# A change to a kernel

A Trainium2 kernel in Tile for eight cores. Each change is traced through the code before it is run; then its result is given, and at the end why.

## The inputs

From the reference program:

~~~python
kernel_name = 'mk_conv_seq_d2_conv_nchw512_101b3e'
~~~

The reference program's inputs, by name, type and shape, before any split over the cores:

~~~text
x: bfloat16 [8, 512, 32, 32]
L0_conv_gn_w: bfloat16 [512]
L0_conv_gn_b: bfloat16 [512]
L0_conv_qkv_w: bfloat16 [1536, 512]
L0_conv_qkv_b: bfloat16 [1536]
L0_conv_proj_w: bfloat16 [512, 512]
L0_conv_proj_b: bfloat16 [512]
L1_conv_wq: bfloat16 [512, 512]
L1_conv_wk: bfloat16 [512, 512]
L1_conv_wv: bfloat16 [512, 512]
L1_conv_wo: bfloat16 [512, 512]
L1_conv_ln_w: bfloat16 [512]
L1_conv_ln_b: bfloat16 [512]
~~~

## The kernel

This version passes the check below. Lines that stand in the diff are not repeated here, as marked.

~~~python
import numpy as np
from concourse import mybir, bass
from concourse.masks import make_identity
from concourse.libnrt import PhysicalAddress, get_dma_mask_from_physical, logical_to_physical_core_id
from concourse.kernels.custom_comms.operand import DstId, remote_transfer
BF = mybir.dt.bfloat16
F32 = mybir.dt.float32
FH = mybir.dt.float16
U8 = mybir.dt.uint8
AF = mybir.ActivationFunctionType
ALU = mybir.AluOpType
ET = mybir.EngineType
AX = mybir.AxisListType
PSUM = bass.MemoryType.PSUM
EPS = 1e-5
NPB = 8
def input_shard_spec():
    return {"x": (("core_a", "core_b", "hbm"), None, None, None)}
def attention_order(tasks):
    S_COST, AV_COST, EXP = 0.265, 0.275, 0.925
    t_pe, act_free = 0.0, 0.0
    exp_end, av_end, group_free = {}, {}, {}
    fill_free = [0.0, 0.0]
    order, us, ua = [], 0, 0
    pending = list(tasks)
    done_at = {}
    while us < 64 or ua < 64 or pending:
        cands = []
        if us < 64:
            need = [k for k in tasks if k["deadline"] <= us and k["name"] not in done_at]
            if need:
                ready_s = None
            else:
                ready_s = max([exp_end.get(us - 2, 0.0)] + [done_at[k["name"]] for k in tasks if k["deadline"] == us])
                if us - NPB >= 0 and us - NPB not in av_end:
                    ready_s = None
            if ready_s is not None:
                cands.append((ready_s, 0, "S"))
        if ua < us and ua in exp_end:
            p, jt = ua // 16, ua % 8
            vname = ("v", p, jt // 4)
            if vname in done_at:
                r = max(exp_end[ua] + 0.1, done_at[vname])
                if jt == 0:
                    r = max(r, group_free.get(ua // 8 - 1, 0.0))
                cands.append((r, 1, "A"))
        for k in pending:
            if k["after"] is not None and k["after"] not in group_free:
                continue
            if any(d not in done_at for d in k.get("deps", ())):
                continue
            r = fill_free[0]
            if k["after"] is not None:
                r = max(r, group_free[k["after"]])
            for d in k.get("deps", ()):
                r = max(r, done_at[d])
            urgent = k["deadline"] - us <= 3
            cands.append((r, -1 if urgent else 2, k))
            break
        now = [c for c in cands if c[0] <= t_pe + 1e-9]
        if now:
            c = min(now, key=lambda c: c[1])
        else:
            c = min(cands, key=lambda c: (c[0], c[1]))
            t_pe = max(t_pe, c[0])
        if c[2] == "S":
            t_pe += S_COST
            s = max(t_pe + 0.15, act_free)
            act_free = exp_end[us] = s + EXP
            order.append(("S", us))
            us += 1
        elif c[2] == "A":
            t_pe += AV_COST
            av_end[ua] = t_pe
            if ua % 8 == 7:
                group_free[ua // 8] = t_pe + 1.1
            order.append(("A", ua))
            ua += 1
        else:
            k = c[2]
            t_pe += k["cost"]
            pending.remove(k)
            done_at[k["name"]] = t_pe + 1.0
            fill_free = [fill_free[1], t_pe + 0.9]
            order.append(("F", k["name"]))
    return order
def kernel(tc, ins, outs):
    nc = tc.nc
    out = outs[0]
    x = ins["x"][0].rearrange("c h w -> c (h w)")
    qkv_w, proj_w = ins["L0_conv_qkv_w"], ins["L0_conv_proj_w"]
# ... lines 92 to 101 stand in the diff
        ident = cp.tile([128, 128], BF, name="ident")
# ... lines 103 to 122 stand in the diff
        xTb = cp.tile([128, 8, 512], F32, name="xTb")
        attT = cp.tile([128, 4, 1024], FH, name="attT")
        x1Tb = cp.tile([128, 8, 512], BF, name="x1Tb")
        x1b = cp.tile([128, 4, 1024], BF, name="x1b")
        imp = cp.tile([128, 8], F32, name="imp")
        impc = cp.tile([128, 8], F32, name="impc")
# ... lines 129 to 138 stand in the diff
        pp = ap_es.enter_context(tc.tile_pool(name="pbuf", bufs=NPB))
        atp = ap_es.enter_context(tc.tile_pool(name="attb", bufs=2))
        x_sb = ap.tile([128, 4, 1024], BF, name="x_sb")
        xT = ap.tile([128, 8, 512], BF, name="xT")
        h_sb = ap.tile([128, 4, 1024], FH, name="h_sb")
        wqkvT = ap.tile([128, 4, 1536], BF, name="wqkvT")
        QT = ap.tile([128, 4, 1024], FH, name="QT")
        KT = ap.tile([128, 4, 1024], FH, name="KT")
        vaug = ap.tile([128, 8, 8, 65], FH, name="vaug")
# ... lines 148 to 213 stand in the diff
                for k in range(4):
                    nc.tensor.matmul(ps[:], lhsT=wqkvT[:, k, base + p * 128:base + (p + 1) * 128],
                                     rhs=h_sb[:, k, hf * 512:(hf + 1) * 512], start=(k == 0), stop=(k == 3))
                if kind == "q":
                    nc.vector.tensor_scalar(out=QT[:, p, hf * 512:(hf + 1) * 512], in0=ps[:], scalar1=col(2, p), scalar2=None, op0=ALU.add)
                else:
                    nc.vector.tensor_copy(out=KT[:, p, hf * 512:(hf + 1) * 512], in_=ps[:])
            def v_task(p, g):
                ps = fill()
                for j in range(4):
                    jt = 4 * g + j
# ... lines 225 to 232 stand in the diff
                s = sps.tile([128, 2, 512], F32, tag="s", name="s")
                for a in range(2):
                    nc.tensor.matmul(s[:, a, :], lhsT=KT[64 * a:64 * a + 64, p, jt * 128:(jt + 1) * 128],
                                     rhs=QT[64 * a:64 * a + 64, p, hf * 512:(hf + 1) * 512], start=True, stop=True)
                pt = pp.tile([128, 2, 512], FH, tag="pt", name="pt")
                nc.scalar.activation(pt[:], s[:], AF.Exp, scale=0.125)
                pts[u] = pt
            def a_task(u):
                p, hf, jt = u // 16, (u // 8) % 2, u % 8
                if jt == 0:
                    accs[u // 8] = [aps.tile([128, 4, 128], F32, tag=f"acc{a}", name=f"acc{a}") for a in range(2)]
                acc, pt = accs[u // 8], pts[u]
                for a in range(2):
                    for it in range(4):
                        nc.tensor.matmul(acc[a][:, it, 0:65], lhsT=pt[:, a, it * 128:(it + 1) * 128],
                                         rhs=vaug[:, jt, 2 * p + a, :], start=(jt == 0 and it == 0), stop=(jt == 7 and it == 3))
                if jt == 7:
                    att = atp.tile([128, 4, 2, 64], FH, tag="att", name="att")
                    for a in range(2):
                        lc = lall[:, (u // 8) * 8 + a * 4:(u // 8) * 8 + a * 4 + 4]
                        nc.vector.tensor_copy(out=lc, in_=acc[a][:, :, 64])
                        rl = atp.tile([128, 4], F32, tag=f"rl{a}", name=f"rl{a}")
                        nc.vector.reciprocal(out=rl[:], in_=lc)
# ... lines 256 to 280 stand in the diff
                    nc.tensor.matmul(ps[:], lhsT=attT[:, k, t * 128:(t + 1) * 128], rhs=wprojT[:, k, :], start=(k == 0), stop=(k == 3))
                nc.vector.tensor_tensor(out=xTb[:, t, :], in0=ps[:], in1=xTb[:, t, :], op=ALU.add)
                nc.gpsimd.tensor_copy(out=x1Tb[:, t, :], in_=xTb[:, t, :])
            tasks, fns = [], {}
            def add(name, cost, fn, deadline=1000, after=None, deps=()):
                tasks.append(dict(name=name, cost=cost, deadline=deadline, after=after, deps=deps))
                fns[name] = fn
            def add_qk(kind, p, hf, dl):
# ... lines 289 to 310 stand in the diff
                    if kind == "S":
# ... lines 312 to 341 stand in the diff
        P = lp.tile([128, 2, 256], BF, name="P")
# ... lines 343 to 378 stand in the diff
                ot, hf = chunks[c]
                ps = chp.tile([128, 512], F32, tag="ch", name="ch")
                for k in range(4):
                    nc.tensor.matmul(ps[:], lhsT=wovT[:, k, ot * 128:(ot + 1) * 128], rhs=x1b[:, k, hf * 512:(hf + 1) * 512],
                                     start=(k == 0), stop=False)
                chps[c] = ps
            def chunk_fin(c):
                ot, hf = chunks[c]
                ps = chps[c]
                for s in range(2):
# ... lines 389 to 485 stand in the diff
                        nc.tensor.matmul(ps[:], lhsT=PT[:, j, i * 128:(i + 1) * 128], rhs=vo[:, j, :], start=(j == 0), stop=(j == 1))
# ... lines 487 to 493 stand in the diff
                for arm in tc.SwitchCoreId([ET.Pool], n=256):
                    rnk = arm.logical % 8
                    dst = logical_to_physical_core_id(arm.logical - rnk, arm.node_id_4, trn_type="TRN2")
                    pa = PhysicalAddress.from_phys(dst)
                    if rnk == 0:
                        cc.wait_entry_barrier(synchronizes=[b[:] for b in big])
                        continue
                    m = get_dma_mask_from_physical(arm.pa.phys, dst)
                    es_ = [e for e in range(16) if m >> e & 1][:8]
                    for c, (ot, hf) in enumerate(chunks):
                        cc.remote_dma_fused([remote_transfer(
                            dst_ids=[DstId(rid=pa.rid, pnc=pa.pnc)], dma_engine_mask=sum(1 << e for e in es_),
                            remote_sem=cc.sems[c].sem, src=yb[:, ot, hf * 512:(hf + 1) * 512], dst=big[c][:, rnk - 1, :])])
                with tc.If(pid == 0):
                    of = out.rearrange("b c h w -> c b (h w)")
                    for c, (ot, hf) in enumerate(chunks):
                        rows, cols = slice(ot * 128, (ot + 1) * 128), slice(hf * 512, (hf + 1) * 512)
                        nc.sync.dma_start(out=of[rows, 0, cols], in_=yb[:, ot, cols])
                        cc.wait_inc(cc.sems[c], 56, acquire=[big[c][:]])
                        nc.sync.dma_start(out=of[rows, 1:8, cols], in_=big[c][:])
~~~

## The check

Each version is built for the chip and then run in the instruction-level simulator with its race detector on. The run must end, and the outputs must be finite and agree with the reference within bounds. A version can fail by a data race, a semaphore race, a deadlock, NaN or inf, wrong values, a read of memory that it has not written, or a refusal by the build. The simulator fills memory that was never written with NaN and refuses most reads of bytes that still belong to an earlier tile. Tile gives a tile its slot at its first write; tiles of one tag take their slots in the order in which the code first writes them, while other ready work may be reordered; a deadlock over slots is found when the kernel is built. The race detector takes semaphore waits and drains, with what follows from them, as order. Queue order serves between TensorE's matmuls and transposes, except in the row-tile case below; on another engine it does not order a compute instruction's write after an earlier compute instruction's read, whatever the distance. It also counts as data races, when nothing orders them, two engines on one PSUM bank and 32-partition quadrant, reads included; two matmuls from different row tiles of one tiling mode into one bank and quadrant; and two Pool instructions in which different Q7 cores both read or both write the same 16 partitions, the cores being counted from each operand's start partition. A wait on an engine's compute instruction covers its earlier compute instructions. Most reads of SBUF or PSUM bytes last written under another tensor's name are refused, padding included.

## Change 1, to the kernel above

~~~diff
--- before.py
+++ after.py
@@ -92,10 +92,10 @@
     wq, wk, wv, wo = (ins["L1_conv_" + n] for n in ("wq", "wk", "wv", "wo"))
     pid = nc.partition_id()
     gmat = np.kron(np.eye(8), np.ones((16, 16)) / 16.0).astype(np.float32)
-    tri = (np.triu(np.ones((128, 128)), 1) * 1e-30).astype(np.float32)
-    gmat_d = nc.inline_tensor(gmat, name="gmat_tab")
-    tri_d = nc.inline_tensor(tri, name="tri_tab")
-    iota_d = nc.inline_tensor(np.tile(np.arange(256, dtype=np.float32), (128, 1)), name="iota_tab")
+    trin = (np.tril(np.ones((128, 128)), -1) * -1e-30).astype(np.float32)
+    rconst = np.tile(128.0 * (7 - np.arange(8)), (128, 1)).astype(np.float32)
+    tabs = np.concatenate([gmat, trin, rconst, np.tile(np.arange(256), (128, 1))], axis=1).astype(np.float32)
+    tabs_d = nc.inline_tensor(tabs, name="tabs_tab")
     from contextlib import ExitStack
     with ExitStack() as es:
         cp = es.enter_context(tc.tile_pool(name="const", bufs=1))
@@ -103,20 +103,24 @@
         identh = cp.tile([128, 128], FH, name="identh")
         identf = cp.tile([128, 128], F32, name="identf")
         onesf = cp.tile([128, 128], F32, name="onesf")
-        onesb = cp.tile([128, 128], BF, name="onesb")
-        G = cp.tile([128, 128], F32, name="G")
-        tri_t = cp.tile([128, 128], F32, name="tri_t")
-        iotaf = cp.tile([128, 256], F32, name="iotaf")
+        onesb = cp.tile([128, 1], BF, name="onesb")
+        nones = cp.tile([128, 1], BF, name="nones")
+        tabs_t = cp.tile([128, 520], F32, name="tabs_t")
+        G, trin_t, rconst_t, iotaf = tabs_t[:, 0:128], tabs_t[:, 128:256], tabs_t[:, 256:264], tabs_t[:, 264:520]
         iota = cp.tile([128, 256], BF, name="iota")
-        mhalf = cp.tile([128, 4], F32, name="mhalf")
+        epsc = cp.tile([128, 2], F32, name="epsc")
+        dum = cp.tile([128, 2], F32, name="dum")
         vrows = cp.tile([32, 128], BF, name="vrows")
-        vec = cp.tile([128, 32], F32, name="vec")
-        bvb = cp.tile([128, 4, 128], BF, name="bvb")
-        pbrow = cp.tile([1, 512], BF, name="pbrow")
-        cb = cp.tile([128, 512], F32, name="cb")
+        vec = cp.tile([128, 24], F32, name="vec")
+        bvr = cp.tile([128, 512], BF, name="bvr")
+        pbr = cp.tile([128, 512], BF, name="pbr")
+        lnb_b = cp.tile([128, 4, 128], BF, name="lnb_b")
         wprojT = cp.tile([128, 4, 512], BF, name="wprojT")
         wqT = cp.tile([128, 4, 512], BF, name="wqT")
         wkT = cp.tile([128, 4, 512], BF, name="wkT")
+        wqc = cp.tile([128, 4, 512], FH, name="wqc")
+        wkc = cp.tile([128, 4, 512], FH, name="wkc")
+        wmean = cp.tile([128, 8], F32, name="wmean")
         woT = cp.tile([128, 4, 512], BF, name="woT")
         wvn = cp.tile([128, 4, 512], BF, name="wvn")
         wovT = cp.tile([128, 4, 512], BF, name="wovT")
@@ -129,10 +133,11 @@
         impm = cp.tile([128, 8], U8, name="impm")
         junk = cp.tile([128, 512], BF, name="junk")
         imprs = cp.tile([128, 1024], F32, name="imprs")
-        dg = cp.tile([128, 8, 128], F32, name="dg")
-        C = cp.tile([128, 8, 1024], BF, name="C")
+        D = [cp.tile([128, max(t, 1) * 128], BF, name=f"D{t}") for t in range(8)]
+        own = cp.tile([128, 8], F32, name="own")
+        dia = cp.tile([128, 8], F32, name="dia")
         lall = cp.tile([128, 64], F32, name="lall")
-        GNW, GNB, QB, VB, LNW, LNB = (lambda k: (lambda t: vec[:, k * 4 + t:k * 4 + t + 1]))(0), None, None, None, None, None
+        dgp = es.enter_context(tc.tile_pool(name="dgp", bufs=2))
         col = lambda k, t: vec[:, k * 4 + t:k * 4 + t + 1]
         ap_es = ExitStack()
         ap = ap_es.enter_context(tc.tile_pool(name="attn", bufs=1))
@@ -148,66 +153,87 @@
         stat = ap.tile([128, 4, 2], F32, name="stat")
         gst = ap.tile([128, 4, 2], F32, name="gst")
         bs = ap.tile([128, 4, 2, 6], F32, name="bs")
-        ag = ap.tile([128, 4, 2], F32, name="ag")
         gv = ap.tile([128, 4], F32, name="gv")
         ga = ap.tile([128, 4], F32, name="ga")
         gb = ap.tile([128, 4], F32, name="gb")
         junk0 = ap.tile([128, 1024], BF, name="junk0")
         for t in range(4):
-            nc.scalar.dma_start(out=x_sb[:, t, :], in_=x[t * 128:(t + 1) * 128, :])
+            nc.sync.dma_start(out=x_sb[:, t, :], in_=x[t * 128:(t + 1) * 128, :])
         for g in (1, 0, 2):
             nc.sync.dma_start(out=wqkvT[:, :, g * 512:g * 512 + 128], in_=qkv_w[g * 512:g * 512 + 128, :], transpose=True)
+        nc.vector.memset(dum[:], 1.0)
+        nc.vector.memset(x1Tb[:, 0, :], 0.0)
+        nc.scalar.activation(dum[:, 1:2], dum[:, 0:1], AF.Sqrt)
         for k, (name, lo) in enumerate((("L0_conv_gn_w", 0), ("L0_conv_gn_b", 0), ("L0_conv_qkv_b", 0),
                                         ("L0_conv_qkv_b", 1024), ("L1_conv_ln_w", 0), ("L1_conv_ln_b", 0))):
+            if k == 3:
+                continue
             nc.gpsimd.dma_start(out=vrows[4 * k:4 * k + 4, :], in_=ins[name][lo:lo + 512].rearrange("(t p) -> t p", p=128))
-        nc.gpsimd.dma_start(out=G[:], in_=gmat_d[:, :])
-        nc.gpsimd.dma_start(out=pbrow[:], in_=ins["L0_conv_proj_b"][:].rearrange("(a o) -> a o", a=1))
-        nc.gpsimd.dma_start(out=tri_t[:], in_=tri_d[:, :])
-        nc.gpsimd.dma_start(out=iotaf[:], in_=iota_d[:, :])
+            if k == 0:
+                nc.gpsimd.dma_start(out=tabs_t[:], in_=tabs_d[:, :])
+        make_identity(nc, ident[:])
+        row = lambda n, lo: ins[n][lo:lo + 512].partition_broadcast(128)
+        nc.gpsimd.dma_start(out=vrows[12:16, :], in_=ins["L0_conv_qkv_b"][1024:1536].rearrange("(t p) -> t p", p=128))
+        nc.gpsimd.dma_start(out=bvr[:], in_=row("L0_conv_qkv_b", 1024))
+        nc.gpsimd.dma_start(out=pbr[:], in_=row("L0_conv_proj_b", 0))
         nc.gpsimd.dma_start(out=wvn[:], in_=wv[:, :].rearrange("(t p) c -> p t c", p=128))
         for g in (1, 0, 2):
             nc.sync.dma_start(out=wqkvT[:, :, g * 512 + 128:(g + 1) * 512], in_=qkv_w[g * 512 + 128:(g + 1) * 512, :], transpose=True)
         nc.sync.dma_start(out=xT[:], in_=x, transpose=True)
-        for dst, src in ((wprojT, proj_w), (woT, wo), (wkT, wk), (wqT, wq)):
+        for dst, src in ((wprojT, proj_w), (wkT, wk), (wqT, wq), (woT, wo)):
             nc.sync.dma_start(out=dst[:], in_=src[:, :], transpose=True)
-        make_identity(nc, ident[:])
+        nc.gpsimd.memset(vaug[:, :, :, 64:65], 1.0)
+        make_identity(nc, identh[:])
         make_identity(nc, identf[:])
-        make_identity(nc, identh[:])
         nc.gpsimd.memset(onesf[:], 1.0)
         nc.gpsimd.memset(onesb[:], 1.0)
-        nc.gpsimd.memset(mhalf[:], -0.5)
-        nc.gpsimd.memset(vaug[:, :, :, 64:65], 1.0)
+        nc.gpsimd.memset(nones[:], -1.0)
+        nc.gpsimd.memset(epsc[:, 0:1], EPS)
+        nc.gpsimd.memset(epsc[:, 1:2], 512 * EPS)
         nc.gpsimd.memset(impc[:], 0.0)
+        nc.gpsimd.memset(own[:], 0.0)
+        nc.gpsimd.tensor_copy(out=iota[:], in_=iotaf)
+        for t in range(8):
+            nc.gpsimd.tensor_tensor(out=xTb[:, t, :], in0=xT[:, t, :], in1=pbr[:], op=ALU.add)
         with ExitStack() as pes:
             sps = pes.enter_context(tc.tile_pool(name="s_ps", bufs=2, space=PSUM))
             aps = pes.enter_context(tc.tile_pool(name="a_ps", bufs=1, space=PSUM))
             fps = pes.enter_context(tc.tile_pool(name="f_ps", bufs=2, space=PSUM))
             fill = lambda: fps.tile([128, 512], F32, tag="f", name="fill")
             filb = lambda: fps.tile([128, 512], BF, tag="f", name="fillb")
-            vps = filb()
-            nc.tensor.transpose(vps[:, 0:24], vrows[0:24, :], ident[0:24, 0:24])
-            nc.vector.tensor_copy(out=vec[:, 0:24], in_=vps[:, 0:24])
-            for t in (0, 1, 3):
+            with tc.manual_schedule(engines={ET.PE, ET.Activation, ET.DVE}):
+                wps = fill()
+                for i in range(14):
+                    nc.tensor.matmul(wps[:], lhsT=x1Tb[:, 0, 0:128], rhs=x1Tb[:, 0, :], start=True, stop=True)
+                vps = filb()
+                nc.tensor.transpose(vps[:, 0:24], vrows[0:24, :], ident[0:24, 0:24])
+                for t in (0, 1, 3):
+                    for hf in range(2):
+                        nc.vector.bn_stats(out=bs[:, t, hf, :], in_=x_sb[:, t, hf * 512:(hf + 1) * 512])
+                    nc.vector.bn_aggr(out=stat[:, t, :], in_=bs[:, t, :, :])
+                    nc.vector.scalar_tensor_tensor(out=stat[:, t, 1:2], in0=stat[:, t, 0:1], scalar=stat[:, t, 0:1],
+                                                   in1=stat[:, t, 1:2], op0=ALU.mult, op1=ALU.add)
+                    if t == 0:
+                        nc.vector.tensor_copy(out=vec[:], in_=vps[:, 0:24])
+                nc.scalar.activation(junk0[:], x_sb[:, 2, :], AF.Copy, scale=1.0 / 1024, accum_out=stat[:, 2, 0:1])
+                nc.scalar.activation(junk0[:], x_sb[:, 2, :], AF.Square, scale=1.0 / 32, accum_out=stat[:, 2, 1:2])
+                gps = fill()
+                nc.tensor.matmul(gps[:, 0:8], lhsT=G, rhs=stat[:].rearrange("p t s -> p (t s)"), start=True, stop=True)
+                nc.vector.tensor_copy(out=gst[:].rearrange("p t s -> p (t s)"), in_=gps[:, 0:8])
+                nc.vector.tensor_tensor(out=gv[:], in0=gst[:, :, 0], in1=gst[:, :, 0], op=ALU.mult)
+                nc.vector.scalar_tensor_tensor(out=gv[:], in0=gst[:, :, 1], scalar=EPS, in1=gv[:], op0=ALU.add, op1=ALU.subtract)
+                nc.scalar.activation(gv[:], gv[:], AF.Sqrt)
+                nc.vector.reciprocal(out=gv[:], in_=gv[:])
+                nc.vector.tensor_tensor(out=ga[:], in0=gv[:], in1=vec[:, 0:4], op=ALU.mult)
+                nc.vector.tensor_tensor(out=gb[:], in0=gst[:, :, 0], in1=ga[:], op=ALU.mult)
+                nc.vector.tensor_tensor(out=gb[:], in0=vec[:, 4:8], in1=gb[:], op=ALU.subtract)
                 for hf in range(2):
-                    nc.vector.bn_stats(out=bs[:, t, hf, :], in_=x_sb[:, t, hf * 512:(hf + 1) * 512])
-                nc.vector.bn_aggr(out=ag[:, t, :], in_=bs[:, t, :, :])
-                nc.vector.scalar_tensor_tensor(out=stat[:, t, 1:2], in0=ag[:, t, 0:1], scalar=ag[:, t, 0:1],
-                                               in1=ag[:, t, 1:2], op0=ALU.mult, op1=ALU.add)
-                nc.vector.tensor_copy(out=stat[:, t, 0:1], in_=ag[:, t, 0:1])
-            nc.scalar.activation(junk0[:], x_sb[:, 2, :], AF.Copy, scale=1.0 / 1024, accum_out=stat[:, 2, 0:1])
-            nc.scalar.activation(junk0[:], x_sb[:, 2, :], AF.Square, scale=1.0 / 32, accum_out=stat[:, 2, 1:2])
-            gps = fill()
-            nc.tensor.matmul(gps[:, 0:8], lhsT=G[:], rhs=stat[:].rearrange("p t s -> p (t s)"), start=True, stop=True)
-            nc.vector.tensor_copy(out=gst[:].rearrange("p t s -> p (t s)"), in_=gps[:, 0:8])
-            nc.vector.tensor_tensor(out=gv[:], in0=gst[:, :, 0], in1=gst[:, :, 0], op=ALU.mult)
-            nc.vector.scalar_tensor_tensor(out=gv[:], in0=gst[:, :, 1], scalar=EPS, in1=gv[:], op0=ALU.add, op1=ALU.subtract)
-            nc.gpsimd.tensor_tensor(out=gv[:], in0=gv[:], in1=mhalf[:], op=ALU.pow)
-            nc.vector.tensor_tensor(out=ga[:], in0=gv[:], in1=vec[:, 0:4], op=ALU.mult)
-            nc.vector.tensor_tensor(out=gb[:], in0=gst[:, :, 0], in1=ga[:], op=ALU.mult)
-            nc.vector.tensor_tensor(out=gb[:], in0=vec[:, 4:8], in1=gb[:], op=ALU.subtract)
-            for t in range(4):
-                nc.vector.tensor_scalar(out=h_sb[:, t, :], in0=x_sb[:, t, :], scalar1=ga[:, t:t + 1], scalar2=gb[:, t:t + 1],
-                                        op0=ALU.mult, op1=ALU.add)
+                    sl = slice(hf * 512, (hf + 1) * 512)
+                    for t in range(3):
+                        nc.vector.tensor_scalar(out=h_sb[:, t, sl], in0=x_sb[:, t, sl], scalar1=ga[:, t:t + 1], scalar2=gb[:, t:t + 1],
+                                                op0=ALU.mult, op1=ALU.add)
+                    nc.scalar.activation(h_sb[:, 3, sl], x_sb[:, 3, sl], AF.Identity, scale=ga[:, 3:4], bias=gb[:, 3:4])
+                nc.scalar.activation(dum[:, 1:2], dum[:, 0:1], AF.Exp)
             def qk_task(kind, p, hf):
                 ps = fill()
                 base = 0 if kind == "q" else 512
@@ -225,8 +251,10 @@
                     for k in range(4):
                         nc.tensor.matmul(ps[:, j * 128:(j + 1) * 128], lhsT=h_sb[:, k, jt * 128:(jt + 1) * 128],
                                          rhs=wqkvT[:, k, 1024 + p * 128:1024 + (p + 1) * 128], start=(k == 0), stop=(k == 3))
-                nc.vector.tensor_copy(out=vaug[:, 4 * g:4 * g + 4, 2 * p:2 * p + 2, 0:64],
-                                      in_=ps[:].rearrange("p (j a d) -> p j a d", j=4, a=2))
+                for j in range(4):
+                    nc.vector.tensor_tensor(out=vaug[:, 4 * g + j, 2 * p:2 * p + 2, 0:64],
+                                            in0=ps[:, j * 128:(j + 1) * 128].rearrange("p (a d) -> p a d", a=2),
+                                            in1=bvr[:, p * 128:(p + 1) * 128].rearrange("p (a d) -> p a d", a=2), op=ALU.add)
             pts, accs, atts = {}, {}, {}
             def s_task(u):
                 p, hf, jt = u // 16, (u // 8) % 2, u % 8
@@ -256,25 +284,23 @@
                         nc.vector.tensor_tensor(out=att[:, :, a, :], in0=acc[a][:, :, 0:64],
                                                 in1=rl[:].unsqueeze(2).to_broadcast([128, 4, 64]), op=ALU.mult)
                     atts[u // 8] = att
+                    if u // 8 < 7:
+                        attT_dma(u // 8)
+            def attT_dma(g):
+                p, hf = g // 2, g % 2
+                nc.sync.dma_start(out=attT[:, p, hf * 512:(hf + 1) * 512].rearrange("c (t i) -> c t i", t=4),
+                                  in_=atts[g][:].rearrange("p t a d -> p (t a d)"), transpose=True)
             def attT_task(g):
                 p, hf = g // 2, g % 2
                 ps = fps.tile([128, 512], FH, tag="f", name="fillh")
                 for it in range(4):
                     nc.tensor.transpose(ps[:, it * 128:(it + 1) * 128], atts[g][:, it, :, :].rearrange("p a d -> p (a d)"), identh[:])
                 nc.vector.tensor_copy(out=attT[:, p, hf * 512:(hf + 1) * 512], in_=ps[:])
-            def cb_task():
-                ps = fill()
-                for k in range(4):
-                    nc.tensor.matmul(ps[:], lhsT=bvb[:, k, :], rhs=wprojT[:, k, :], start=(k == 0), stop=False)
-                nc.tensor.matmul(ps[:], lhsT=onesb[0:1, :], rhs=pbrow[:], start=False, stop=True)
-                nc.vector.tensor_copy(out=cb[:], in_=ps[:])
-                for t in range(8):
-                    nc.gpsimd.tensor_tensor(out=xTb[:, t, :], in0=xT[:, t, :], in1=cb[:], op=ALU.add)
-            def wov_task(k):
-                ps = fill()
-                for m in range(4):
-                    nc.tensor.matmul(ps[:], lhsT=wvn[:, m, k * 128:(k + 1) * 128], rhs=woT[:, m, :], start=(m == 0), stop=(m == 3))
-                nc.vector.tensor_copy(out=wovT[:, k, :], in_=ps[:])
+            def wcen_task(i, k):
+                w, wc, m = ((wkT, wkc), (wqT, wqc))[i] + (wmean[:, 4 * i + k:4 * i + k + 1],)
+                nc.vector.tensor_reduce(out=m, in_=w[:, k, :], axis=AX.X, op=ALU.add)
+                nc.vector.tensor_scalar(out=m, in0=m, scalar1=1.0 / 512, scalar2=None, op0=ALU.mult)
+                nc.vector.tensor_scalar(out=wc[:, k, :], in0=w[:, k, :], scalar1=m, scalar2=None, op0=ALU.subtract)
             def proj_task(t, ps_fn=fill):
                 ps = ps_fn()
                 for k in range(4):
@@ -289,22 +315,13 @@
                 add((kind, p, hf), 1.06, lambda: qk_task(kind, p, hf), dl)
             def add_v(p, g):
                 add(("v", p, g), 1.06, lambda: v_task(p, g), 16 * p + 4 * g + 5)
-            def add_attT(g):
-                add(("attT", g), 0.27, lambda: attT_task(g), after=g)
             add_qk("k", 0, 0, 0); add_qk("q", 0, 0, 0)
             add_qk("k", 0, 1, 4); add_v(0, 0); add_v(0, 1); add_qk("q", 0, 1, 8)
             for p in range(1, 4):
                 add_qk("k", p, 0, 16 * p); add_qk("q", p, 0, 16 * p); add_qk("k", p, 1, 16 * p + 4)
                 add_v(p, 0); add_v(p, 1); add_qk("q", p, 1, 16 * p + 8)
-                add_attT(2 * p - 2)
-                if p == 2:
-                    add(("cb",), 1.3, cb_task)
-                add_attT(2 * p - 1)
-            for k in range(4):
-                add(("wov", k), 1.06, (lambda k: lambda: wov_task(k))(k))
-            add_attT(6)
-            nc.vector.tensor_copy(out=bvb[:], in_=vec[:, 12:16].unsqueeze(2).to_broadcast([128, 4, 128]))
-            nc.vector.tensor_copy(out=iota[:], in_=iotaf[:])
+            for t in range(4):
+                add(("proj", t), 1.06, (lambda t: lambda: proj_task(t))(t), after=6)
             order = attention_order(tasks)
             with tc.manual_schedule(engines={ET.PE, ET.Activation, ET.DVE}):
                 for kind, arg in order:
@@ -312,30 +329,35 @@
                         s_task(arg)
                     elif kind == "A":
                         a_task(arg)
+                        if arg >= 24 and arg % 2 == 0 and arg < 40:
+                            wcen_task((arg - 24) // 8, (arg - 24) // 2 % 4)
+                        if arg == 40:
+                            for k in range(4):
+                                nc.vector.tensor_scalar(out=lnb_b[:, k, :], in0=onesf[:], scalar1=col(5, k), scalar2=512.0 ** -0.5,
+                                                        op0=ALU.mult, op1=ALU.mult)
                     else:
                         fns[arg]()
-                for t in range(4):
-                    proj_task(t)
+                nc.scalar.activation(dum[:, 1:2], dum[:, 0:1], AF.Sqrt)
                 attT_task(7)
         ap_es.close()
-        lp = es.enter_context(tc.tile_pool(name="l1", bufs=1))
+        lp = es.enter_context(tc.tile_pool(name="l1", bufs=1, reuse_waits="tile"))
         yb = lp.tile([128, 4, 1024], BF, name="yb")
         big = [lp.tile([128, 7, 512], BF, name=f"big{c}") for c in range(8)]
         xsel = lp.tile([128, 4, 256], BF, name="xsel")
         S = lp.tile([128, 8, 256], BF, name="S")
         ST = lp.tile([128, 2, 1024], BF, name="ST")
         rank = lp.tile([128, 8], F32, name="rank")
-        qn = lp.tile([128, 2, 512], BF, name="qn")
-        kn = lp.tile([128, 2, 512], BF, name="kn")
-        qnT = lp.tile([128, 4, 256], BF, name="qnT")
-        knT = lp.tile([128, 4, 256], BF, name="knT")
+        kn = lp.tile([128, 2, 512], FH, name="kn")
+        knT = lp.tile([128, 4, 256], FH, name="knT")
+        q2T = lp.tile([128, 4, 256], BF, name="q2T")
+        qsq = lp.tile([128, 4, 256], BF, name="qsq")
         vo = lp.tile([128, 2, 512], BF, name="vo")
-        lbs = lp.tile([128, 4, 6], F32, name="lbs")
-        lag = lp.tile([128, 4, 2], F32, name="lag")
-        lrs = lp.tile([128, 4], F32, name="lrs")
-        lnm = lp.tile([128, 4], F32, name="lnm")
+        lbs = lp.tile([128, 6], F32, name="lbs")
+        lag = lp.tile([128, 2], F32, name="lag")
+        rk = lp.tile([128, 2], F32, name="rk")
+        rq = lp.tile([128, 2], F32, name="rq")
+        Tj = lp.tile([128, 256], F32, name="Tj")
         sc = lp.tile([128, 2, 256], F32, name="sc")
-        mx = lp.tile([128, 2], F32, name="mx")
         nmx = lp.tile([128, 2], F32, name="nmx")
         rsum = lp.tile([128, 2], F32, name="rsum")
         rrs = lp.tile([128, 2], F32, name="rrs")
@@ -343,36 +365,39 @@
         PT = lp.tile([128, 2, 256], BF, name="PT")
         delta = lp.tile([128, 2, 512], BF, name="delta")
         with ExitStack() as pes:
-            chp = pes.enter_context(tc.tile_pool(name="ch_ps", bufs=4, space=PSUM))
-            wp = pes.enter_context(tc.tile_pool(name="w_ps", bufs=3, space=PSUM))
-            rp = pes.enter_context(tc.tile_pool(name="r_ps", bufs=1, space=PSUM))
+            wp = pes.enter_context(tc.tile_pool(name="w_ps", bufs=5, space=PSUM, reuse_waits="tile"))
+            chp = pes.enter_context(tc.tile_pool(name="ch_ps", bufs=2, space=PSUM, reuse_waits="tile"))
+            rp = pes.enter_context(tc.tile_pool(name="r_ps", bufs=1, space=PSUM, reuse_waits="tile"))
             work = lambda: wp.tile([128, 512], F32, tag="w", name="work")
-            workb = lambda n: wp.tile([128, n], BF, tag="w", name="workb")
+            workt = lambda n, dt: wp.tile([128, n], dt, tag="w", name="workt")
             def imp_sq(t):
                 nc.scalar.activation(junk[:], xTb[:, t, :], AF.Square, accum_out=imp[:, t:t + 1])
-            def imp_half(hf):
-                sl = slice(4 * hf, 4 * hf + 4)
-                nc.vector.tensor_scalar(out=impm[:, sl], in0=imp[:, sl], scalar1=3.4e38, scalar2=None, op0=ALU.is_le)
-                nc.vector.copy_predicated(impc[:, sl], impm[:, sl], imp[:, sl])
-                for t in range(4 * hf, 4 * hf + 4):
-                    nc.vector.tensor_scalar(out=dg[:, t, :], in0=identf[:], scalar1=impc[:, t:t + 1], scalar2=None, op0=ALU.mult)
+            dgs = {}
+            def imp_dg(t):
+                nc.vector.tensor_scalar(out=impm[:, t:t + 1], in0=imp[:, t:t + 1], scalar1=3.4e38, scalar2=None, op0=ALU.is_le)
+                nc.vector.copy_predicated(impc[:, t:t + 1], impm[:, t:t + 1], imp[:, t:t + 1])
+                dgs[t] = dgp.tile([128, 128], F32, tag="dg", name="dg")
+                nc.vector.tensor_scalar(out=dgs[t][:], in0=identf[:], scalar1=impc[:, t:t + 1], scalar2=None, op0=ALU.mult)
+            def imp_row(t):
                 ps = work()
-                for j in range(4):
-                    nc.tensor.matmul(ps[:, j * 128:(j + 1) * 128], lhsT=onesf[:], rhs=dg[:, 4 * hf + j, :], start=True, stop=True)
-                nc.scalar.copy(out=imprs[:, hf * 512:(hf + 1) * 512], in_=ps[:])
-            def cmp_range(t, lo, hi):
-                d0, d1 = t * 128, t * 128 + 128
-                for a, b, op in ((lo, min(hi, d0), ALU.is_lt), (max(lo, d1), hi, ALU.is_le)):
-                    if a < b:
-                        nc.vector.tensor_scalar(out=C[:, t, a:b], in0=imprs[:, a:b], scalar1=impc[:, t:t + 1], scalar2=None, op0=op)
-                if lo <= d0 < hi:
-                    nc.vector.scalar_tensor_tensor(out=C[:, t, d0:d1], in0=imprs[:, d0:d1], scalar=impc[:, t:t + 1],
-                                                   in1=tri_t[:], op0=ALU.subtract, op1=ALU.is_lt)
-            def x1_transpose(t):
-                ps = workb(512)
-                for k in range(4):
-                    nc.tensor.transpose(ps[:, k * 128:(k + 1) * 128], x1Tb[:, t, k * 128:(k + 1) * 128], ident[:])
-                nc.scalar.copy(out=x1b[:, :, t * 128:(t + 1) * 128], in_=ps[:].rearrange("p (k n) -> p k n", k=4))
+                nc.tensor.matmul(ps[:, 0:128], lhsT=onesf[:], rhs=dgs[t][:], start=True, stop=True)
+                nc.scalar.copy(out=imprs[:, t * 128:(t + 1) * 128], in_=ps[:, 0:128])
+            def cmp_tile(t):
+                if t:
+                    nc.vector.tensor_scalar(out=D[t][:], in0=imprs[:, 0:t * 128], scalar1=impc[:, t:t + 1], scalar2=0.0,
+                                            op0=ALU.is_ge, op1=ALU.add, accum_out=own[:, t:t + 1])
+                nc.vector.scalar_tensor_tensor(out=junk[:, 0:128], in0=imprs[:, t * 128:(t + 1) * 128], scalar=impc[:, t:t + 1],
+                                               in1=trin_t, op0=ALU.subtract, op1=ALU.is_gt, accum_out=dia[:, t:t + 1])
+            rps = rp.tile([128, 8], F32, name="rps")
+            def rank_mm(t):
+                for a in range(t):
+                    nc.tensor.matmul(rps[:, a:a + 1], lhsT=D[t][:, a * 128:(a + 1) * 128], rhs=nones[:],
+                                     start=(t == 1), stop=(t == 7 and a == 6))
+            def wov_task(k):
+                ps = work()
+                for m in range(4):
+                    nc.tensor.matmul(ps[:], lhsT=wvn[:, m, k * 128:(k + 1) * 128], rhs=woT[:, m, :], start=(m == 0), stop=(m == 3))
+                nc.scalar.copy(out=wovT[:, k, :], in_=ps[:])
             chunks = [(ot, hf) for hf in range(2) for ot in range(4)]
             chps = {}
             def chunk_wov(c):
@@ -389,97 +414,119 @@
                     nc.tensor.matmul(ps[:], lhsT=delta[:, s, ot * 128:(ot + 1) * 128], rhs=ST[:, s, hf * 512:(hf + 1) * 512],
                                      start=False, stop=(s == 1))
                 nc.vector.tensor_tensor(out=yb[:, ot, hf * 512:(hf + 1) * 512], in0=ps[:], in1=x1b[:, ot, hf * 512:(hf + 1) * 512], op=ALU.add)
+            for t in range(8):
+                nc.sync.dma_start(out=x1b[:, :, t * 128:(t + 1) * 128], in_=x1Tb[:, t, :], transpose=True)
             with tc.manual_schedule(engines={ET.PE, ET.Activation, ET.DVE}):
                 for t in range(4):
                     imp_sq(t)
+                    imp_dg(t)
+                    imp_row(t)
                 for t in range(4, 8):
                     proj_task(t, work)
                     imp_sq(t)
-                imp_half(0)
-                for t in range(4):
-                    x1_transpose(t)
-                for t in range(4):
-                    cmp_range(t, 0, 512)
-                imp_half(1)
-                for t in range(4, 8):
-                    x1_transpose(t)
-                rps = rp.tile([128, 8], F32, name="rps")
-                for c in range(4):
-                    chunk_wov(c)
-                for t in range(4):
-                    cmp_range(t, 512, 1024)
-                for t in range(4, 8):
-                    cmp_range(t, 0, 1024)
-                for n in range(8):
-                    for t in range(8):
-                        nc.tensor.matmul(rps[:, n:n + 1], lhsT=C[:, t, n * 128:(n + 1) * 128], rhs=onesb[:, 0:1],
-                                         start=(t == 0), stop=(t == 7))
-                nc.vector.tensor_copy(out=rank[:], in_=rps[:])
+                    if t == 4:
+                        for a in range(4):
+                            cmp_tile(a)
+                    imp_dg(t)
+                    if t > 4:
+                        imp_row(t - 1)
+                        cmp_tile(t - 1)
+                imp_row(7)
+                cmp_tile(7)
+                for k in range(4):
+                    wov_task(k)
+                for t in range(1, 8):
+                    rank_mm(t)
+                nc.vector.tensor_tensor(out=own[:], in0=own[:], in1=dia[:], op=ALU.add)
+                nc.vector.tensor_tensor(out=rank[:], in0=own[:], in1=rconst_t, op=ALU.add)
+                nc.vector.tensor_tensor(out=rank[:, 0:7], in0=rps[:, 0:7], in1=rank[:, 0:7], op=ALU.add)
+                gps_ = [work() for _ in range(2)]
                 for t in range(8):
                     nc.vector.tensor_scalar(out=S[:, t, :], in0=iota[:], scalar1=rank[:, t:t + 1], scalar2=None, op0=ALU.is_equal)
+                    for c in range(4):
+                        nc.tensor.matmul(gps_[c // 2][:, (c % 2) * 256:(c % 2 + 1) * 256], lhsT=x1Tb[:, t, c * 128:(c + 1) * 128],
+                                         rhs=S[:, t, :], start=(t == 0 and c % 2 == 0), stop=(t == 7 and c % 2 == 1))
+                nc.vector.tensor_copy(out=xsel[:, 0:2, :], in_=gps_[0][:].rearrange("p (a n) -> p a n", a=2))
+                nc.scalar.copy(out=xsel[:, 2:4, :], in_=gps_[1][:].rearrange("p (a n) -> p a n", a=2))
+                kps = []
+                for s in range(2):
+                    ps = work()
+                    for k in range(4):
+                        nc.tensor.matmul(ps[:], lhsT=xsel[:, k, s * 128:(s + 1) * 128], rhs=wkc[:, k, :], start=(k == 0), stop=(k == 3))
+                    kps.append(ps)
+                nc.scalar.activation(junk[:], kps[0][:], AF.Square, scale=512.0 ** -0.5, accum_out=lag[:, 0:1])
+                nc.vector.bn_stats(out=lbs[:], in_=kps[1][:])
+                nc.vector.bn_aggr(out=rk[:], in_=lbs[:].unsqueeze(1))
+                nc.vector.tensor_copy(out=lag[:, 1:2], in_=rk[:, 1:2])
+                nc.scalar.activation(rk[:], lag[:], AF.Sqrt, bias=epsc[:, 0:1])
+                nc.vector.reciprocal(out=rk[:], in_=rk[:])
+                nc.scalar.activation(kn[:, 0, :], kps[0][:], AF.Copy, scale=rk[:, 0:1])
+                nc.vector.tensor_scalar(out=kn[:, 1, :], in0=kps[1][:], scalar1=rk[:, 1:2], scalar2=None, op0=ALU.mult)
                 for cc in range(2):
                     ps = work()
                     for c2 in range(2):
                         c = 2 * cc + c2
-                        for t in range(8):
-                            nc.tensor.matmul(ps[:, c2 * 256:(c2 + 1) * 256], lhsT=x1Tb[:, t, c * 128:(c + 1) * 128], rhs=S[:, t, :],
-                                             start=(t == 0), stop=(t == 7))
-                    (nc.scalar.copy if cc else nc.vector.tensor_copy)(
-                        out=xsel[:, 2 * cc:2 * cc + 2, :], in_=ps[:].rearrange("p (a n) -> p a n", a=2))
-                for w, dst, off in ((wkT, kn, 0), (wqT, qn, 2)):
+                        for k in range(4):
+                            nc.tensor.matmul(ps[:, c2 * 256:(c2 + 1) * 256], lhsT=wqc[:, k, c * 128:(c + 1) * 128], rhs=xsel[:, k, :],
+                                             start=(k == 0), stop=(k == 3))
+                    nc.scalar.activation(qsq[:, 2 * cc:2 * cc + 2, :].rearrange("p a n -> p (a n)"), ps[:], AF.Square)
+                    for c2 in range(2):
+                        c = 2 * cc + c2
+                        nc.vector.tensor_scalar(out=q2T[:, c, :], in0=ps[:, c2 * 256:(c2 + 1) * 256], scalar1=col(4, c), scalar2=None, op0=ALU.mult)
+                tps = workt(1024, FH)
+                for k in range(4):
                     for s in range(2):
-                        i = off + s
-                        ps = work()
-                        for k in range(4):
-                            nc.tensor.matmul(ps[:], lhsT=xsel[:, k, s * 128:(s + 1) * 128], rhs=w[:, k, :], start=(k == 0), stop=(k == 3))
-                        nc.vector.bn_stats(out=lbs[:, i, :], in_=ps[:])
-                        nc.vector.bn_aggr(out=lag[:, i, :], in_=lbs[:, i:i + 1, :])
-                        nc.vector.tensor_scalar(out=lrs[:, i:i + 1], in0=lag[:, i, 1:2], scalar1=EPS, scalar2=None, op0=ALU.add)
-                        nc.gpsimd.tensor_tensor(out=lrs[:, i:i + 1], in0=lrs[:, i:i + 1], in1=mhalf[:, 0:1], op=ALU.pow)
-                        nc.vector.scalar_tensor_tensor(out=lnm[:, i:i + 1], in0=lag[:, i, 0:1], scalar=-1.0, in1=lrs[:, i:i + 1],
-                                                       op0=ALU.mult, op1=ALU.mult)
-                        nc.scalar.activation(dst[:, s, :], ps[:], AF.Identity, scale=lrs[:, i:i + 1], bias=lnm[:, i:i + 1])
-                for s in range(2):
-                    ps = workb(1024)
-                    for t in range(8):
-                        nc.tensor.transpose(ps[:, t * 128:(t + 1) * 128], S[:, t, s * 128:(s + 1) * 128], ident[:])
-                    nc.vector.tensor_copy(out=ST[:, s, :], in_=ps[:])
-                for src, dst, eng in ((kn, knT, 0), (qn, qnT, 1)):
-                    ps = workb(1024)
+                        nc.tensor.transpose(tps[:, k * 256 + s * 128:k * 256 + (s + 1) * 128], kn[:, s, k * 128:(k + 1) * 128], identh[:])
+                rqs = work()
+                for i in range(2):
                     for k in range(4):
-                        for s in range(2):
-                            nc.tensor.transpose(ps[:, k * 256 + s * 128:k * 256 + (s + 1) * 128], src[:, s, k * 128:(k + 1) * 128], ident[:])
+                        nc.tensor.matmul(rqs[:, i:i + 1], lhsT=qsq[:, k, i * 128:(i + 1) * 128], rhs=onesb[:], start=(k == 0), stop=(k == 3))
+                for k in range(4):
+                    if k % 2:
+                        nc.scalar.activation(knT[:, k, :], tps[:, k * 256:(k + 1) * 256], AF.Identity, scale=col(4, k), bias=col(5, k))
+                    else:
+                        nc.vector.tensor_scalar(out=knT[:, k, :], in0=tps[:, k * 256:(k + 1) * 256], scalar1=col(4, k), scalar2=col(5, k),
+                                                op0=ALU.mult, op1=ALU.add)
+                nc.scalar.activation(rq[:], rqs[:, 0:2], AF.Sqrt, bias=epsc[:, 1:2])
+                nc.scalar.activation(dum[:, 1:2], dum[:, 0:1], AF.Exp)
+                nc.vector.reciprocal(out=rq[:], in_=rq[:])
+                vps_ = [work() for _ in range(2)]
+                def vo_mm(s):
                     for k in range(4):
-                        if eng == 0:
-                            nc.vector.tensor_scalar(out=dst[:, k, :], in0=ps[:, k * 256:(k + 1) * 256], scalar1=col(4, k), scalar2=col(5, k),
-                                                    op0=ALU.mult, op1=ALU.add)
-                        else:
-                            nc.scalar.activation(dst[:, k, :], ps[:, k * 256:(k + 1) * 256], AF.Identity, scale=col(4, k), bias=col(5, k))
-                vps_ = []
-                for s in range(2):
-                    ps = work()
-                    for k in range(4):
-                        nc.tensor.matmul(ps[:], lhsT=xsel[:, k, s * 128:(s + 1) * 128], rhs=wovT[:, k, :], start=(k == 0), stop=(k == 3))
-                    nc.vector.tensor_copy(out=vo[:, s, :], in_=ps[:])
+                        nc.tensor.matmul(vps_[s][:], lhsT=xsel[:, k, s * 128:(s + 1) * 128], rhs=wovT[:, k, :], start=(k == 0), stop=(k == 3))
+                vo_mm(0)
+                tj = work()
+                for k in range(4):
+                    nc.tensor.matmul(tj[:, 0:256], lhsT=lnb_b[:, k, :], rhs=knT[:, k, :], start=(k == 0), stop=(k == 3))
+                nc.scalar.copy(out=Tj[:], in_=tj[:, 0:256])
                 sp = work()
                 for i in range(2):
                     for k in range(4):
-                        nc.tensor.matmul(sp[:, i * 256:(i + 1) * 256], lhsT=qnT[:, k, i * 128:(i + 1) * 128], rhs=knT[:, k, :],
+                        nc.tensor.matmul(sp[:, i * 256:(i + 1) * 256], lhsT=q2T[:, k, i * 128:(i + 1) * 128], rhs=knT[:, k, :],
                                          start=(k == 0), stop=(k == 3))
-                nc.vector.tensor_scalar(out=sc[:].rearrange("p a n -> p (a n)"), in0=sp[:], scalar1=512.0 ** -0.5, scalar2=80.0,
-                                        op0=ALU.mult, op1=ALU.min)
+                vo_mm(1)
                 for i in range(2):
-                    nc.vector.tensor_scalar(out=sc[:, i, :], in0=sc[:, i, :], scalar1=-80.0, scalar2=-3e38, op0=ALU.max, op1=ALU.max,
-                                            accum_out=mx[:, i:i + 1])
-                nc.vector.tensor_scalar(out=nmx[:], in0=mx[:], scalar1=-1.0, scalar2=None, op0=ALU.mult)
-                for i in range(2):
+                    nc.vector.scalar_tensor_tensor(out=sc[:, i, :], in0=sp[:, i * 256:(i + 1) * 256], scalar=rq[:, i:i + 1], in1=Tj[:],
+                                                   op0=ALU.mult, op1=ALU.add)
+                    nc.vector.tensor_scalar(out=sc[:, i, :], in0=sc[:, i, :], scalar1=-80.0, scalar2=80.0, op0=ALU.max, op1=ALU.min)
+                    nc.vector.tensor_reduce(out=nmx[:, i:i + 1], in_=sc[:, i, :], axis=AX.X, op=ALU.max)
+                    nc.vector.tensor_scalar(out=nmx[:, i:i + 1], in0=nmx[:, i:i + 1], scalar1=-1.0, scalar2=None, op0=ALU.mult)
                     nc.scalar.activation(P[:, i, :], sc[:, i, :], AF.Exp, bias=nmx[:, i:i + 1], accum_out=rsum[:, i:i + 1])
+                for s in range(2):
+                    (nc.scalar.copy if s == 0 else nc.vector.tensor_copy)(out=vo[:, s, :], in_=vps_[s][:])
+                chunk_wov(0)
+                for s in range(2):
+                    ps = workt(1024, BF)
+                    for t in range(8):
+                        nc.tensor.transpose(ps[:, t * 128:(t + 1) * 128], S[:, t, s * 128:(s + 1) * 128], ident[:])
+                    (nc.scalar.copy if s == 0 else nc.vector.tensor_copy)(out=ST[:, s, :], in_=ps[:])
                 nc.vector.reciprocal(out=rrs[:], in_=rsum[:])
-                ps = workb(512)
+                ps = workt(512, BF)
                 for j in range(2):
                     for i in range(2):
                         nc.tensor.transpose(ps[:, j * 256 + i * 128:j * 256 + (i + 1) * 128], P[:, i, j * 128:(j + 1) * 128], ident[:])
                 nc.vector.tensor_copy(out=PT[:].rearrange("p a n -> p (a n)"), in_=ps[:])
+                chunk_wov(1)
                 for i in range(2):
                     ps = work()
                     for j in range(2):
@@ -487,7 +534,7 @@
                     nc.vector.scalar_tensor_tensor(out=delta[:, i, :], in0=ps[:], scalar=rrs[:, i:i + 1], in1=vo[:, i, :],
                                                    op0=ALU.mult, op1=ALU.subtract)
                 for c in range(8):
-                    if c >= 4:
+                    if c >= 2:
                         chunk_wov(c)
                     chunk_fin(c)
             with tc.collective(replica_groups=[list(range(8))], shared_outs=[b[:] for b in big], sems=8) as cc:
~~~

### Trace

1. The hunks in order, without judgement.
 - Tables: `gmat`, `trin`, `rconst` and the iota are joined into one inline tensor `tabs`, 128+128+8+256 = 520 columns.
 - Constants: `tabs_t` with the slices `G, trin_t, rconst_t, iotaf`; `nones`, `epsc`, `dum`, `bvr`, `pbr`, `lnb_b`, `wqc`, `wkc`, `wmean`. `C` and `dg` become `D[t]`, `own`, `dia` and a pool `dgp` of 2.
 - Prologue: x loads on `nc.sync`, warm-up matmuls on `x1Tb[:, 0, :]`, Sqrt in place of Pool pow, all under `manual_schedule`.
 - Attention: V bias added in `v_task`; `attT_dma` for groups 0 to 6; `wcen_task`; proj 0 to 3 as tasks with `after=6`.
 - Layer 1 tiles: fp16 `kn`, `knT`; new `q2T`, `qsq`, `Tj`, `rk`, `rq`. PSUM pools 5 + 2 + 1.
 - Helpers: `imp_dg`, `imp_row`, `cmp_tile`, `rank_mm`, `wov_task`.
 - Layer 1 body: eight DMA transposes into `x1b`, then a rewritten schedule; chunks are prefetched 2 deep.

2. Tables. `G` is 0:128, `trin_t` 128:256, `rconst_t` 256:264, `iotaf` 264:520, which ends at the 520 of `tabs_t`. All come from one DMA, `out=tabs_t[:], in_=tabs_d[:, :]`, both float32. `vec` shrinks to 24 columns, and the highest use is `col(5, 3)` = 23. Closed.

3. Warm-up matmuls: who wrote `x1Tb[:, 0, :]`? `nc.vector.memset(x1Tb[:, 0, :], 0.0)` did, and only for index 0. `wps`, `vps`, `gps` share tag `f` with 2 slots. `gps` takes the slot of `wps`, whose only accessors are the matmuls. No reader is missing, and the dependency is PE on itself.

4. Group norm. `bn_aggr` fills `stat[:, t, :]` for t = 0, 1, 3, and ACT accumulators fill t = 2. `gv` = E[x²] + EPS − mean², then Sqrt, then `reciprocal`, which equals the old power −0.5. `h_sb` is written for t = 0..2 by DVE and t = 3 by ACT, in both halves. Every element has a writer before `qk_task`.

5. V bias. `bvr` is a partition broadcast of `qkv_b[1024:1536]`, column p*128 + a*64 + d, matching `ps` column j*128 + a*64 + d. `pbr` takes over the projection bias in `xTb`. Softmax weights sum to one after division by `lc`, so adding the bias to v replaces `cb`.

6. `attT_dma`. The source column is t*128 + (a d), its partition i; the destination is `c t i`, with 512 columns split as 4 blocks of 128. This is the layout of the `wqkvT` transposes. The element is fp16, two bytes, and the issuer is sync, which the Trainium skill requires for the plain DMA transpose. Does proj 0 to 3 come too early? Those tokens need hf = 0, that is groups 0, 2, 4, 6, and `after=6` places them behind unit 55. Closed.

7. `wcen_task`: units 24, 26, 28, 30 give i = 0, k = 0..3; units 32 to 38 give i = 1, k = 0..3. All eight blocks of `wkc` and `wqc` are written. The mean runs over output channels at fixed input channel, so the projected rows have mean zero.

8. Rank. `D[t][p, n]` is 1 where an earlier-tile token n is at least as important as p, and `own` counts these. A token n in tile a is beaten by 128 − sum over p of D for each t > a; hence `rconst` = 128*(7 − a) and `nones` = −1. On the diagonal, n < p compares against −1e-30, so ties go to the earlier token, as before. PSUM: only t = 1, a = 0 has `start`, which clears the bank's bits; each later column first overwrites and then adds, as the Trainium skill's PSUM page describes. The accumulator operator of `scalar_tensor_tensor` is not printed; a sum is what the count needs.

9. `gps_`: each bank holds two column groups, c even and c odd. `start=(t == 0 and c % 2 == 0)` clears the bank once, and c odd finds clear bits and overwrites. No second `start` hits an open group. Closed.

10. Scores. `q2T` = centred q times the norm weight; `rq` = 1/sqrt(sum + 512·EPS), which already includes 512^−0.5; `Tj` carries the bias term with the same factor. The algebra matches the old normalised product.

11. Slots of `w` (5): `vps_[0]`, `tj`, `sp`, `vps_[1]` are live together, four; ST's first tile takes the fifth, and the next waits on `tj` or `sp`, whose readers stand earlier in program order. `dgp`: dg6 waits for dg4, whose `imp_row(4)` is issued at t = 5. `ch` (2): chunk 2 follows `chunk_fin(0)`. No cycle.

12. The moved production of `x1b`. Printed before the last `manual_schedule`:
 `for t in range(8):`
 `nc.sync.dma_start(out=x1b[:, :, t * 128:(t + 1) * 128], in_=x1Tb[:, t, :], transpose=True)`
 Who wrote `x1Tb[:, t, :]` by then? t = 0..3: `proj_task(t)`, run as tasks in the attention loop, ends with `nc.gpsimd.tensor_copy(out=x1Tb[:, t, :], in_=xTb[:, t, :])`. For these the source is ready.
 For t = 4..7 the only writer is `proj_task(t, work)`, called in `for t in range(4, 8):` inside the block that comes after the DMA loop. The memset covers index 0 alone.

13. Could the schedule rescue this? Dependencies follow the traced order: the read of `x1Tb[:, 4, :]` is traced before its write, so the write becomes a write after read and waits for the DMA. Reordering of ready work keeps that edge. The removed `x1_transpose(t)` for t = 4..7 stood after `proj_task`; its replacement does not. On every schedule the t = 4 DMA reads 512 bf16 per partition never written under `x1Tb`. `x1Tb` lives in `const`, opened before every other printed pool, and no line writes those bytes earlier. The finding stands.

14. Consequence if the read were let through: `x1b[:, :, 512:1024]` would hold NaN, go through `chunk_wov` with hf = 1 into `yb` and out. It is met later than the read itself.

15. Weighing. Steps 2 to 11 close, save the unprinted accumulator convention, which would act later in the same phase. Step 12 is certain: the transposes for t = 4 to 7 read `x1Tb` rows whose writer is traced afterwards. The forecast is a read of never-written memory, with NaN as its second face.

Verdict before the run: it reads memory that it has not written, or goes out of bounds (chance of passing: 4 in 100).

### Result

The version read memory that it had not written, or went out of bounds.

~~~text
concourse.bass_interp.WorkerFailure: Worker process crashed during simulation: 1 (exit code 1), 2 (exit code 1), 3 (exit code 1), 4 (exit code 1), 5 (exit code 1), 6 (exit code 1), 7 (exit code 1), 8 (exit code 1)
Worker 1 raised RuntimeError: Attempt to read data for sbuf tensor x1Tb_130 (id: 32) accessed memory that's uninitialized
(The other workers' errors are in this exception's `raised`, and on stderr.)
~~~

## Trying a fix

Steps 12 and 13 found this fault: the message's tensor `x1Tb_130` is the tile `x1Tb`, read unwritten, and all eight workers crash alike. The repair has to trace the transposes of tiles 4 to 7 behind their `proj_task(t, work)`; tiles 0 to 3 may stay.

~~~diff
--- before.py
+++ after.py
@@ -415,5 +415,5 @@
                                      start=False, stop=(s == 1))
                 nc.vector.tensor_tensor(out=yb[:, ot, hf * 512:(hf + 1) * 512], in0=ps[:], in1=x1b[:, ot, hf * 512:(hf + 1) * 512], op=ALU.add)
-            for t in range(8):
+            for t in range(4):
                 nc.sync.dma_start(out=x1b[:, :, t * 128:(t + 1) * 128], in_=x1Tb[:, t, :], transpose=True)
             with tc.manual_schedule(engines={ET.PE, ET.Activation, ET.DVE}):
@@ -424,4 +424,5 @@
                 for t in range(4, 8):
                     proj_task(t, work)
+                    nc.sync.dma_start(out=x1b[:, :, t * 128:(t + 1) * 128], in_=x1Tb[:, t, :], transpose=True)
                     imp_sq(t)
                     if t == 4:
~~~

Each late transpose now follows the Pool copy that writes its `x1Tb` row, so it gains a read-after-write wait, and `chunk_wov` still comes later. The sync queue is outside the manual schedule's engine set, as with `attT_dma`, and all eight transposes stay on one issuer. No tile or slot is added. The remaining risk is a race or wrong values in the rewritten ranking and attention, which the crash hid; the trace's steps on them weigh towards a pass. Chance of passing: 80 in 100.

The patched version passed the check.

The pass confirms that the fault is gone and that nothing it hid fails in the simulator; the patched version was not run on a chip. The patch cures the fault and gives up no part of the change: tiles 0 to 3 keep their early transposes. The whole loop could also stand behind the `proj_task(t, work)` loop. "all eight workers crash alike" goes further than what is printed: all eight exit with code 1, but only Worker 1's error is printed, and it names `x1Tb`.

## Why change 1 failed

A read waits only for writes traced before it, and a write traced later waits for the read. The rule is the language's dependency tracking, which follows the code's order. Before the change `x1_transpose(t)` for t = 4 to 7 stood behind `proj_task(t, work)`, so each read followed its write.

A chip would be harmed: columns 512 to 1023 of `x1b` would be transposed from stale SBUF bytes and reach `yb` and the output.

The trace in hindsight. Step 12 decided it, with step 13 showing that no scheduling rescues the read. Step 1 is false where it puts the whole prologue "all under `manual_schedule`": the x loads, the memset of `x1Tb[:, 0, :]` and the first Sqrt stand before that block. Step 6 is too narrow about the issuer: the Trainium skill's DMA page allows the plain DMA transpose from SP or ACT, and sync is one of the two. Step 11 leaves out `rqs`, which is first written just before `vps_[0]` and may still hold the fifth slot for a while; its reader, the Sqrt into `rq`, stands before ST's first tile, so the conclusion that there is no cycle holds. The patched version keeps those lines, so its pass settles the open doubts as far as the simulator goes: the accumulator operator of `cmp_tile` in step 8, the `attT_dma` layout in step 6 and the absence of a slot deadlock in step 11. Step 14's NaN path was not run, since the read was refused first.

To carry over. When a per-tile transpose is moved out of a schedule into a loop of its own, check for every index that the write of that source slice stands earlier in traced order, because a read traced first is not made to wait for a later write.
